# Fusing the two halves of the VectorE C-multiply and of the ScalarE state save in the Mamba scan, with new semaphore counts and a new unit split

A Trainium2 kernel in raw Bass, reviewed for correctness before it was run.

## The reference

~~~python
import numpy as np
import jax
import jax.numpy as jnp
def _softmax(x, axis=-1):
    return jax.nn.softmax(x, axis=axis)
def _gelu(x):
    return jax.nn.gelu(x, approximate=True)
def _silu(x):
    return jax.nn.silu(x)
def _sigmoid(x):
    return jax.nn.sigmoid(x)
def _layernorm(x, axis=-1, eps=1e-05):
    m = jnp.mean(x, axis=axis, keepdims=True)
    v = jnp.var(x, axis=axis, keepdims=True)
    return (x - m) / jnp.sqrt(v + eps)
def _scatter_add(tgt, idx, src, axis=0):
    return tgt.at[idx].add(src)
def _segment_sum(src, seg, n):
    return jax.ops.segment_sum(src, seg, n)
kernel_name = 'mk_adaln_d1_jaxref_r2_b91329'
def setup_inputs(seed: int=0):
    np.random.seed(seed)
    _w = jnp.asarray
    def _L0_attn_setup():
        import jax, jax.numpy as jnp
        import numpy as np
        from jax import lax
        D_MODEL = 512
        D_STATE = 16
        D_CONV = 4
        EXPAND = 2
        D_INNER = EXPAND * D_MODEL
        DT_RANK = (D_MODEL + 15) // 16
        BATCH, LENGTH = (2, 512)
        DT_MIN, DT_MAX = (0.001, 0.1)
        def silu(v):
            return v * jax.nn.sigmoid(v)
        key = jax.random.key(seed)
        ks = jax.random.split(key, 8)
        s = lambda n: 1.0 / np.sqrt(n)
        x = jax.random.normal(ks[0], (BATCH, LENGTH, D_MODEL), jnp.float32)
        W_in = jax.random.normal(ks[1], (2 * D_INNER, D_MODEL), jnp.float32) * s(D_MODEL)
        W_conv = jax.random.normal(ks[2], (D_INNER, 1, D_CONV), jnp.float32) * s(D_CONV)
        W_xproj = jax.random.normal(ks[3], (DT_RANK + 2 * D_STATE, D_INNER), jnp.float32) * s(D_INNER)
        dt_init_std = DT_RANK ** (-0.5)
        W_dt = jax.random.uniform(ks[4], (D_INNER, DT_RANK), jnp.float32, minval=-dt_init_std, maxval=dt_init_std)
        dt = jnp.exp(jax.random.uniform(ks[5], (D_INNER,), jnp.float32) * (np.log(DT_MAX) - np.log(DT_MIN)) + np.log(DT_MIN))
        dt = jnp.maximum(dt, dt_init_std)
        b_dt = dt + jnp.log(-jnp.expm1(-dt))
        A_log = jnp.log(jnp.broadcast_to(jnp.arange(1, D_STATE + 1, dtype=jnp.float32), (D_INNER, D_STATE)))
        D = jnp.ones((D_INNER,), jnp.float32)
        W_out = jax.random.normal(ks[6], (D_MODEL, D_INNER), jnp.float32) * s(D_INNER)
        return dict(x=x, W_in=W_in, W_conv=W_conv, W_xproj=W_xproj, W_dt=W_dt, b_dt=b_dt, A_log=A_log, D=D, W_out=W_out)
    _L0_attn_in = _L0_attn_setup()
    def _L0_ffn_setup():
        import jax, jax.numpy as jnp
        import numpy as np
        BLOCK = 16
        _GRID = jnp.array([0.0, 0.5, 1.0, 1.5, 2.0, 3.0, 4.0, 6.0], dtype=jnp.float32)
        _MID = jnp.array([0.25, 0.75, 1.25, 1.75, 2.5, 3.5, 5.0], dtype=jnp.float32)
        def fp4_quant_dequant(x):
            shape = x.shape
            xb = x.reshape(shape[:-1] + (shape[-1] // BLOCK, BLOCK))
            scale = jnp.max(jnp.abs(xb), axis=-1, keepdims=True) / 6.0
            scale = jnp.maximum(scale, jnp.float32(1e-12))
            xn = xb / scale
            idx = jnp.searchsorted(_MID, jnp.abs(xn))
            q = _GRID[idx] * jnp.sign(xn) * scale
            return q.reshape(shape)
        def fp4_linear(x, w):
            xq = fp4_quant_dequant(x)
            wq = fp4_quant_dequant(w)
            return jnp.einsum('bsk,nk->bsn', xq, wq)
        key = jax.random.key(seed)
        k1, k2, k3, k4 = jax.random.split(key, 4)
        H, I = (512, 1408)
        x = jax.random.normal(k1, (4, 2048, H), dtype=jnp.float32)
        w_gate = jax.random.normal(k2, (I, H), dtype=jnp.float32) * 0.02
        w_up = jax.random.normal(k3, (I, H), dtype=jnp.float32) * 0.02
        w_down = jax.random.normal(k4, (H, I), dtype=jnp.float32) * 0.02
        return {'x': x, 'w_gate': w_gate, 'w_up': w_up, 'w_down': w_down}
    _L0_ffn_in = _L0_ffn_setup()
    _L0_c = _w((lambda *s: np.random.randn(*s).astype(np.float32) * 0.05)(1, 512))
    _L0_wmod = _w((lambda *s: np.random.randn(*s).astype(np.float32) * 0.05)(512, 6 * 512) * 512 ** (-0.5))
    _d = {'L0_attn_x': _L0_attn_in['x'], 'L0_attn_W_in': _L0_attn_in['W_in'], 'L0_attn_W_conv': _L0_attn_in['W_conv'], 'L0_attn_W_xproj': _L0_attn_in['W_xproj'], 'L0_attn_W_dt': _L0_attn_in['W_dt'], 'L0_attn_b_dt': _L0_attn_in['b_dt'], 'L0_attn_A_log': _L0_attn_in['A_log'], 'L0_attn_D': _L0_attn_in['D'], 'L0_attn_W_out': _L0_attn_in['W_out'], 'L0_ffn_w_gate': _L0_ffn_in['w_gate'], 'L0_ffn_w_up': _L0_ffn_in['w_up'], 'L0_ffn_w_down': _L0_ffn_in['w_down'], 'L0_c': _L0_c, 'L0_wmod': _L0_wmod}
    _x0 = _d['L0_attn_x']
    _d['L0_attn_x'] = jax.random.normal(jax.random.fold_in(jax.random.key(seed), 1), (1, 8192, 512), dtype=_x0.dtype)
    del _x0
    return _d
def reference(L0_attn_x, L0_attn_W_in, L0_attn_W_conv, L0_attn_W_xproj, L0_attn_W_dt, L0_attn_b_dt, L0_attn_A_log, L0_attn_D, L0_attn_W_out, L0_ffn_w_gate, L0_ffn_w_up, L0_ffn_w_down, L0_c, L0_wmod):
    def _L0_attn_ref(x, W_in, W_conv, W_xproj, W_dt, b_dt, A_log, D, W_out):
        import jax, jax.numpy as jnp
        import numpy as np
        from jax import lax
        D_MODEL = 512
        D_STATE = 16
        D_CONV = 4
        EXPAND = 2
        D_INNER = EXPAND * D_MODEL
        DT_RANK = (D_MODEL + 15) // 16
        BATCH, LENGTH = (2, 512)
        DT_MIN, DT_MAX = (0.001, 0.1)
        def silu(v):
            return v * jax.nn.sigmoid(v)
        xz = x @ W_in.T
        xc, z = jnp.split(xz, 2, axis=-1)
        xc = lax.conv_general_dilated(xc.transpose(0, 2, 1), W_conv, window_strides=(1,), padding=[(D_CONV - 1, 0)], feature_group_count=D_INNER, dimension_numbers=('NCH', 'OIH', 'NCH')).transpose(0, 2, 1)
        xc = silu(xc)
        dbc = xc @ W_xproj.T
        dlt = dbc[..., :DT_RANK]
        Bm = dbc[..., DT_RANK:DT_RANK + D_STATE]
        Cm = dbc[..., DT_RANK + D_STATE:]
        delta = jax.nn.softplus(dlt @ W_dt.T + b_dt)
        A = -jnp.exp(A_log)
        deltaA = jnp.exp(delta[..., None] * A)
        deltaBx = delta[..., None] * Bm[:, :, None, :] * xc[..., None]
        def step(h, inp):
            dA, dBx, c = inp
            h = dA * h + dBx
            return (h, jnp.einsum('bdn,bn->bd', h, c))
        h0 = jnp.zeros((x.shape[0], D_INNER, D_STATE), xc.dtype)
        _, ys = lax.scan(step, h0, (deltaA.swapaxes(0, 1), deltaBx.swapaxes(0, 1), Cm.swapaxes(0, 1)))
        y = ys.swapaxes(0, 1) + xc * D
        y = y * silu(z)
        return y @ W_out.T
    def _L0_ffn_ref(x, w_gate, w_up, w_down):
        import jax, jax.numpy as jnp
        import numpy as np
        BLOCK = 16
        _GRID = jnp.array([0.0, 0.5, 1.0, 1.5, 2.0, 3.0, 4.0, 6.0], dtype=jnp.float32)
        _MID = jnp.array([0.25, 0.75, 1.25, 1.75, 2.5, 3.5, 5.0], dtype=jnp.float32)
        def fp4_quant_dequant(x):
            shape = x.shape
            xb = x.reshape(shape[:-1] + (shape[-1] // BLOCK, BLOCK))
            scale = jnp.max(jnp.abs(xb), axis=-1, keepdims=True) / 6.0
            scale = jnp.maximum(scale, jnp.float32(1e-12))
            xn = xb / scale
            idx = jnp.searchsorted(_MID, jnp.abs(xn))
            q = _GRID[idx] * jnp.sign(xn) * scale
            return q.reshape(shape)
        def fp4_linear(x, w):
            xq = fp4_quant_dequant(x)
            wq = fp4_quant_dequant(w)
            return jnp.einsum('bsk,nk->bsn', xq, wq)
        gate = fp4_linear(x, w_gate)
        y = fp4_linear(x, w_up)
        h = jax.nn.silu(gate) * y
        return fp4_linear(h, w_down)
    x = L0_attn_x
    mod = (_silu(L0_c) @ L0_wmod).reshape(L0_c.shape[0], 6, 1, -1)
    sa, ca, ga, sb, cb, gb = (mod[:, 0], mod[:, 1], mod[:, 2], mod[:, 3], mod[:, 4], mod[:, 5])
    ga = (2 * (ga >= 0) - 1) * jnp.maximum(jnp.abs(ga), 0.25)
    gb = (2 * (gb >= 0) - 1) * jnp.maximum(jnp.abs(gb), 0.25)
    h = _layernorm(x, axis=-1) * (1 + ca) + sa
    x = x + ga * _L0_attn_ref(h, L0_attn_W_in, L0_attn_W_conv, L0_attn_W_xproj, L0_attn_W_dt, L0_attn_b_dt, L0_attn_A_log, L0_attn_D, L0_attn_W_out)
    h = _layernorm(x, axis=-1) * (1 + cb) + sb
    x = x + gb * _L0_ffn_ref(h, L0_ffn_w_gate, L0_ffn_w_up, L0_ffn_w_down)
    return x
_drawn_inputs = setup_inputs
def setup_inputs(seed=0):
    import zlib
    import numpy as np
    out = dict(_drawn_inputs(seed))
    spreads = {'L0_attn_b_dt': (-1.6431779861450195, 0.6), 'L0_attn_D': (1.0, 0.6)}
    factors = {'L0_attn_W_dt': 2.744, 'L0_attn_A_log': 2.905, 'L0_ffn_w_gate': 2.704}
    for name, (base, spread) in spreads.items():
        noise = np.random.default_rng([zlib.crc32(name.encode()), seed]).standard_normal(out[name].shape)
        drawn = base * np.exp(spread * noise) if base else spread * noise
        out[name] = jnp.asarray(drawn.astype(out[name].dtype))
    for name, factor in factors.items():
        out[name] = (out[name] * factor).astype(out[name].dtype)
    return out
~~~

## The kernel before

This version passed the check below.

Parts that the change does not touch are left out, as marked.

~~~python
from contextlib import ExitStack
import concourse.bass as bass
from concourse import mybir
P = 128
F32 = mybir.dt.float32
F32R = mybir.dt.float32r
I32 = mybir.dt.int32
ALU = mybir.AluOpType
ACT = mybir.ActivationFunctionType
AX = mybir.AxisListType
LN_EPS = 1e-5
TILES = 4
T = TILES * P
SLOTS = 8
BC_RING = 4
WIN_RING = 4
UNITS = 64
PE_LAG = 3
POOL_LAG = 2
PARTS = 4
PREP_AT = 20
PART_J = 6
PART_AT = (54, 56, 58, 60)
PART_OUT_AT = (56, 58, 60, 62)
PART_BANK = (0, 1, 0, 1)
PART_ADD_AT = 3
FIRST_Z = {0: (1,), 2: (2,), 3: (3, 4)}
LATE_Z = (1, 2, 3, 4)
FIRST_WIN = {1: 13, 2: 14, 3: 15}
BANK = {
# ... lines 31 to 37 left out
PE_STEPS = {
# ... lines 39 to 51 left out
ACT_STEPS = {
# ... lines 53 to 68 left out
DVE_STEPS = {
# ... lines 70 to 73 left out
POOL_STEPS = {
    6: [("du", 1, 0)], 13: [("newton", 0, 1)], 21: [("du", 2, 0)], 46: [("du", 3, 0)], 60: [("du", 0, 1)],
}
WIN_ORDER = [("i", j) for j in range(8)] + [("z", j) for j in range(8)]
SP_STEPS = {
    0: [("load_xr", 3, -1), ("load_win", 14, 0)], 1: [("load_xr", 2, -1)], 6: [("load_win", 15, 0)],
    11: [("load_xr", 1, -1)], 14: [("load_win", 0, 1), ("save_x1", 0, -1)], 18: [("load_xr", 0, 0)],
    23: [("load_win", 1, 1)], 27: [("load_win", 2, 1)], 30: [("load_win", 3, 1)], 32: [("save_x1", 2, -1)],
    34: [("load_win", 4, 1), ("save_x1", 1, -1)], 42: [("load_win", 5, 1)], 43: [("load_win", 6, 1)],
    46: [("load_win", 7, 1)], 47: [("load_win", 8, 1)], 50: [("save_x1", 3, -1)],
    52: [("load_win", 9, 1), ("load_win", 10, 1), ("load_win", 11, 1)], 56: [("load_x", 0, 2)], 60: [("save_bc", 0, 1)],
    61: [("load_win", 12, 1)], 63: [("load_win", 13, 1)],
}
DVE_C = (
    2, 3, 4, 6, 8, 9, 11, 12, 14, 15, 16, 19, 20, 21, 22, 24, 26, 27, 29, 30, 31, 34, 35, 36, 38, 39, 41, 42, 43, 44,
    45, 47, 48, 51, 52, 53, 55, 57, 58, 59, 60, 61, 63,
)
class Chunk:
    def __init__(self, reg, off):
        self.reg, self.off, self.parity = reg, off, off % 2
    def shift(self, d):
        return Chunk(self.reg, self.off + d)
    def at(self, per, add=0):
        assert self.reg is None or per * self.off + add > 0
# ... lines 98 to 107 left out
def adaln_block(nc, x, w_in, w_conv, w_x, w_dt, b_dt, a_log, d_skip, w_out, w_gate, w_up, w_down, c_vec, w_mod, out):
    L, DM = x.shape
    NB = w_out.shape[1]
    DI = NB * P
    N = a_log.shape[2]
    KT = DM // P
    R = w_dt.shape[0]
    TAPS = w_conv.shape[2]
    DT_ROWS = 3 * R + 2
    PAIRS = NB // 2
    CH = L // T
    assert CH % 2 == 0 and CH >= 6 and PAIRS * N == UNITS and 2 * N == 32 and R == 32
    ITEMS = work_items()
    SHIFT = {(k, a): s for k, a, s, _ in ITEMS}
# ... lines 122 to 138 left out
    stored = nc.dram_tensor("x_after_mamba", (L, DM), F32, kind="Internal").ap()
    bc_rows = nc.dram_tensor("b_c_rows", (L // T * 2 * N, T), F32, kind="Internal").ap()
    mod_rows = nc.dram_tensor("ffn_modulation", (2, DM), F32, kind="Internal").ap()
    F = w_gate.shape[0]
    FT = F // P
    QB = 16
    NUDGE = 1.0 + 2.0 ** -22
    HALF_STEP = 1.5 * 2.0 ** 22
    EXPONENT = 0x7F800000
    OVER_TWO, TO_STEP = 0x40800000, 0x0B400000
    q_gate = nc.dram_tensor("gate_quantised", (F, DM), F32, kind="Internal").ap()
    q_up = nc.dram_tensor("up_quantised", (F, DM), F32, kind="Internal").ap()
    q_down = nc.dram_tensor("down_quantised", (DM, F), F32, kind="Internal").ap()
    assert FT % 2 == 1
    PREP = [[(w_gate, q_gate, 2 * i, 2, 0), (w_up, q_up, 2 * i, 2, 2 * DM)] for i in range(FT // 2)]
    PREP += [[(w_gate, q_gate, FT - 1, 1, 0), (w_up, q_up, FT - 1, 1, DM)]]
    PREP += [[(w_down, q_down, r, 1, 0)] for r in range(KT)]
    PREP_RING = SLOTS // 2 + 2
# ... lines 157 to 169 left out
    with keep:
        def exists_tile(t):
            return t.reg is not None or 0 <= t.off < L // P
        def sem(name, stack=keep):
            return stack.enter_context(nc.semaphore(name))
        ident = keep.enter_context(nc.sbuf_tensor("ident", [P, P], F32))
        eps = keep.enter_context(nc.sbuf_tensor("eps", [P, 1], F32))
        one = keep.enter_context(nc.sbuf_tensor("one", [P, 1], F32))
        coef = keep.enter_context(nc.sbuf_tensor("coef", [P, 2], F32))
        xt = keep.enter_context(nc.sbuf_tensor("xt", [P, TILES, DM], F32))
        late = keep.enter_context(ExitStack())
        def sb_late(name, shape):
            return late.enter_context(nc.sbuf_tensor(name, shape, F32, side="right"))
# ... lines 183 to 189 left out
        prep_loaded = [sem(f"prep_loaded{i}") for i in range(PREP_RING)]
        prep_saved = [sem(f"prep_saved{i}") for i in range(len(PREP))]
        EARLY_ROWS = 4
        early_rows = [buf[:, 2 * i:2 * i + 2, :].rearrange("p a d -> p (a d)") for buf in (xt, h_t) for i in range(2)]
# ... lines 194 to 198 left out
        with mamba:
            def sb(name, shape, dt=F32, stack=mamba):
                return stack.enter_context(nc.sbuf_tensor(name, shape, dt))
# ... lines 202 to 217 left out
            du = sb("du", [P, 2, 2, T])
            slot = sb("slot", [P, SLOTS, 2, T])
            b_row = sb("b_row", [P, BC_RING, T])
            c_row = sb("c_row", [P, BC_RING, T])
            bc_out = sb("bc_out", [2 * N, T])
            dt_parts = sb("dt_parts", [DT_ROWS, T], F32R)
            state = sb("state", [P, NB, N])
            ln_total = sb("ln_total", [P, TILES])
            ln_neg = sb("ln_neg", [P, TILES])
# ... lines 227 to 259 left out
            VECTORS = (("mix", 2, du[:, :, :, :].rearrange("p a b t -> p (a b) t")),
                       ("gate", 5, delta[:, :, :, :].rearrange("p a b t -> p (a b) t")),
                       ("scale", 4, c_row[:, :, :]), ("shift", 3, xr[:, :, :]))
            win_loaded = [sem(f"win_loaded{i}") for i in range(WIN_RING)]
            vec_loaded = [sem(f"vec_loaded{i}") for i in range(len(VECTORS))]
            prep_quant = sem("prep_quant")
            def load_vector(sp, i):
# ... lines 267 to 271 left out
            with setup:
# ... lines 273 to 280 left out
                row_ps = setup.enter_context(nc.psum_tensor("row_ps", [P, 2, DM], F32))
                cols_ps = setup.enter_context(nc.psum_tensor("cols_ps", [P, 2, KT], F32))
                s = lambda name: sem(f"first_{name}", setup)
                c_loaded, rest_loaded = s("c_loaded"), s("rest_loaded")
                mod_loaded = [s(f"mod_loaded{i}") for i in range(2)]
                x_first, split, ones_ready = s("x_first"), s("split"), s("ones_ready")
# ... lines 287 to 289 left out
                LOADS = [(c_loaded, c_in[:, :], c_vec), (x_first, taps[:, :, :], w_conv),
                         (x_first, xt[:, :, :], x[0:T, :].rearrange("(s p) d -> p s d", p=P))]
                LOADS += [(mod_loaded[i], wmod[i], w_mod[:, :, i * DM:(i + 1) * DM]) for i in range(2)]
                REST = [(rate[:, :, :], a_log), (wx[:, :, :], w_x), (dskip[:, :], d_skip)]
# ... lines 294 to 296 left out
                with nc.Block() as block:
# ... lines 298 to 322 left out
                    def _(act):
                        act.wait_ge(c_loaded, 16)
                        act.activation(c_act[:, :], c_in[:, :], ACT.Silu).then_inc(c_ready, 1)
                        act.preload_act_table_set("natural_log_exp_and_others")
# ... lines 327 to 342 left out
                        act.activation(ln_a[:, :], ln_r0[:, :], ACT.Square).then_inc(first_ln, 1)
                        act.wait_ge(rest_loaded, 16 * len(REST))
                        act.activation(rate[:, :, :], rate[:, :, :], ACT.Exp).then_inc(a_exp, 1)
                        act.wait_ge(row_done, 1)
# ... lines 347 to 369 left out
                    def _(dve):
# ... lines 371 to 385 left out
                        dve.tensor_scalar(rate[:, :, :], rate[:, :, :], -1.0, -1e-20, ALU.mult, ALU.min)
                        dve.wait_ge(rest_loaded, 16 * len(REST))
                        dve.tensor_copy(wdt[:, :], wdt_raw).then_inc(split, 1)
                        dve.wait_ge(split, 3)
# ... lines 390 to 394 left out
            ps = lambda name, shape: mamba.enter_context(nc.psum_tensor(name, shape, F32))
            decays_ps = ps("decays", [P, 2, 2, T])
            decay = [decays_ps[:, k, :, :] for k in range(2)]
            y_ps = [ps(f"y_ps{i}", [P, TILES, P]) for i in range(2)]
            work_ps = [ps(f"work_ps{i}", [P, T]) for i in range(2)]
            bank_ready = [sem(f"bank_ready{i}") for i in range(2)]
            bank_free = [sem(f"bank_free{i}") for i in range(2)]
            b_loaded = [sem(f"b_loaded{i}") for i in range(BC_RING)]
            c_loaded = [sem(f"c_loaded{i}") for i in range(BC_RING)]
            c_row_used = [sem(f"c_row_used{i}") for i in range(BC_RING)]
            xr_loaded = [sem(f"xr_loaded{i}") for i in range(TILES)]
            yt_ready = [sem(f"yt_ready{i}") for i in range(2)]
            xr_saved = [sem(f"xr_saved{i}") for i in range(TILES)]
            wout_loaded, rows_done, rows_out, col_done, col_out, own, mix_row, wout_done, mod_saved = (
                sem("wout_loaded"), sem("rows_done"), sem("rows_out"), sem("col_done"), sem("col_out"),
                sem("own"), sem("mix_row"), sem("wout_done"), sem("mod_saved"))
            prep_scales, prep_scaled, prep_rounding, prep_rounded = (
                sem("prep_scales"), sem("prep_scaled"), sem("prep_rounding"), sem("prep_rounded"))
            names = ("x_loaded bc_ready bc_saved cleared ln_ready seed_ready ln_chain xn_ready halo_ready "
                     "xc_ready zs_ready dt_ready "
                     "u_ready ub_ready decay_ready scan_done half_used state_saved "
                     "sum_done xd_ready rows_seen part_done part_out").split()
            S = {n: sem(n) for n in names}
            last_h = [(k, a) for k, a, _, _ in ITEMS if k == "h"][-1]
            def exists(c):
                return c.reg is not None or 0 <= c.off < CH
            def after_scans(step, c):
                return step in ("o", "residual", "save_x1") and c.reg is None and c.off == CH - 1
            def ahead_of_loop(step, c):
                return step in ("ln_sum", "ln_square", "seed", "newton", "ln_apply") and c.reg is None and c.off == 0
            def steps(table, c, pos):
                return [(step, arg, c.shift(d)) for step, arg, d in table.get(pos, ())
                        if exists(c.shift(d)) and not after_scans(step, c.shift(d)) and not ahead_of_loop(step, c.shift(d))]
            def piece_done(kind, arg, c):
                b = BANK[kind, arg]
                return bank_ready[b], uses(kind, arg, c) + 1
            def piece_read(kind, arg, c):
                b = BANK[kind, arg]
                return bank_free[b], uses(kind, arg, c) + 1
            def last_pieces(kind):
                order = [(k, a) for k, a, _, _ in ITEMS if k == kind]
                first = {(k, a): s for k, a, s, _ in ITEMS}
                order.sort(key=lambda ka: -first[ka])
                return {BANK[ka]: ka for ka in order}
            def half_used(u, c):
                return c.at(len(DVE_C), sum(v <= u for v in DVE_C))
            def c_done(u, c):
                return c_row_used[u % BC_RING], c.at(UNITS // BC_RING, u // BC_RING + 1)
            def two(row):
                return row.unsqueeze(1).to_broadcast((P, 2, T))
            def back(c, v):
                return (v, c) if v >= 0 else (v + UNITS, c.shift(-1))
            def forth(c, v):
                return (v, c) if v < UNITS else (v - UNITS, c.shift(1))
            def all_chunks(eng, body):
                for c in range(-1, CH + 1):
                    body(Chunk(None, c))
            def ring_loaded(sems, c, u):
                per = UNITS // len(sems)
                return sems[u % len(sems)], c.at(16 * per, 16 * (u // len(sems) + 1))
            SP_SAVES = {5: (0,), 7: (1,), 9: (2,), 10: (3,), 11: (4,)}
            POOL_SAVES = range(5, len(PREP))
            LAST = len(PREP) - 1
            WOUT_AT = (3, 4, 5, 6)
            with nc.Block() as block:
                @block.sync
                def _(sp):
# ... lines 462 to 478 left out
                    def load_win(i, c):
                        kind, j = WIN_ORDER[i]
                        slot_i = i % WIN_RING
                        before, cb = (i - WIN_RING, c) if i >= WIN_RING else (i - WIN_RING + len(WIN_ORDER), c.shift(-1))
                        if exists(cb):
                            wait(sp, *piece_done(*WIN_ORDER[before], cb))
                        block_i = j + (NB if kind == "z" else 0)
# ... lines 486 to 492 left out
                    def load_b(u, c):
                        src = row(u % N, c)
                        if u == 0:
                            wait(sp, S["bc_saved"], c.at(16, 16))
                            sp.sem_inc(S["rows_seen"], 1)
                        wait(sp, S["ub_ready"], c.at(UNITS, u - BC_RING + 1))
                        sp.dma_start(b_row[:, u % BC_RING, :], src).then_inc(b_loaded[u % BC_RING], 16)
                    def load_c(u, c):
                        src = row(N + u % N, c)
                        v, cc = back(c, u - BC_RING)
                        if exists(cc):
                            wait(sp, *c_done(v, cc))
                        elif u == 0:
                            sp.wait_ge(rows_done, 3)
                        sp.dma_start(c_row[:, u % BC_RING, :], src).then_inc(c_loaded[u % BC_RING], 16)
                    def turn_over(i):
                        if i in SP_SAVES:
                            for r in SP_SAVES[i]:
                                prep_save(sp, r)
                                if r + PREP_RING < len(PREP):
                                    sp.wait_ge(prep_saved[r], 16 * len(PREP[r]))
                                    prep_load(sp, r + PREP_RING)
                    HAVE = {"load_x": load_x, "load_xr": load_xr, "save_x1": save_x1, "load_win": load_win, "save_bc": save_bc}
                    def body(c):
                        for pos in range(UNITS):
                            v, cc = forth(c, pos + 2)
                            if exists(cc):
                                load_b(v, cc)
                            v, cc = forth(c, pos + 1)
                            if exists(cc):
                                load_c(v, cc)
                            if c.reg is None and c.off == 0 and pos in FIRST_WIN:
# ... lines 525 to 537 left out
                    for g in range(2, PREP_RING):
                        prep_load(sp, g)
                    for i in range(2, len(VECTORS)):
                        load_vector(sp, i)
                    sp.dma_start(wout[:, :, :], w_out).then_inc(wout_loaded, 16)
# ... lines 543 to 548 left out
                def _(pool):
                    def du_of(p, c):
                        wait(pool, S["xc_ready"], c.at(1, 1))
                        for j in (2 * p, 2 * p + 1):
                            wait(pool, *piece_read("d", j, c))
                        wait(pool, S["ub_ready"], c.at(UNITS, N * (p - 1)))
                        pool.tensor_tensor(du[:, p % 2, :, :], delta[:, p % 2, :, :], xc[c.parity][:, 2 * p:2 * p + 2, :],
                                           ALU.mult).then_inc(S["u_ready"], 1)
                    def newton(_, c):
                        def chain(op, i):
# ... lines 559 to 590 left out
                    HAVE = {"du": du_of, "newton": newton}
                    def times_b(u, c):
                        p, n = divmod(u, N)
                        if c.reg is None and c.off == 0 and u in range(0, SLOTS, 2):
                            g = PREP_RING + u // 2
                            pool.wait_ge(prep_saved[g], 16 * len(PREP[g]))
                        wait(pool, S["sum_done"], c.at(UNITS, u - SLOTS + 1))
                        wait(pool, *ring_loaded(b_loaded, c, u))
                        if n == 0:
                            wait(pool, S["u_ready"], c.at(PAIRS, p + 1))
                        pool.tensor_tensor(slot[:, u % SLOTS, :, :], du[:, p % 2, :, :],
                                           two(b_row[:, u % BC_RING, :]), ALU.mult).then_inc(S["ub_ready"], 1)
                    def times_c(u, c):
                        h = slot[:, u % SLOTS, :, :]
                        wait(pool, S["state_saved"], c.at(2 * UNITS, 2 * u + 2))
                        wait(pool, *ring_loaded(c_loaded, c, u))
                        pool.tensor_tensor(h, h, two(c_row[:, u % BC_RING, :]), ALU.mult).then_inc(c_row_used[u % BC_RING], 1)
                    def body(c):
                        for pos in range(UNITS):
                            if exists(c):
                                times_b(pos, c)
                            v, cc = back(c, pos - POOL_LAG)
                            if exists(cc) and v not in DVE_C:
                                times_c(v, cc)
                            for step, arg, cc in steps(POOL_STEPS, c, pos):
                                HAVE[step](arg, cc)
# ... lines 617 to 622 left out
                            if c.reg is None and c.off == CH and pos == PART_ADD_AT:
                                pool.wait_ge(S["part_out"], TILES)
                                for s in range(TILES):
                                    pool.wait_ge(xr_loaded[s], 16 * CH)
                                    pool.tensor_tensor(xr[:, s, :], xr[:, s, :], win[:, s, :, :].rearrange("p k q -> p (k q)"), ALU.add)
                    pool.memset(state[:, :, :], 0.0).then_inc(S["cleared"], 1)
                    pool.memset(halo[:, :, :], 0.0).then_inc(S["cleared"], 1)
                    pool.wait_ge(S["cleared"], 3)
                    all_chunks(pool, body)
                @block.scalar
                def _(act):
# ... lines 634 to 661 left out
                    def in_out(j, c):
                        b = BANK["i", j]
                        r = raw[:, j % 2, :]
                        if j >= 2:
                            wait(act, *piece_done("c", j - 2, c))
                        elif c.reg is not None or c.off > 0:
                            wait(act, *piece_done("c", NB - 2 + j, c.shift(-1)))
                        act.activation(r[:, 0:TAPS - 1], halo[:, j, :], ACT.Copy).then_inc(S["halo_ready"], 1)
# ... lines 670 to 683 left out
                    def z_out(j, c):
                        b = BANK["z", j]
                        if c.reg is not None or c.off > 0:
                            wait(act, *piece_read("y", j, c.shift(-1)))
                        elif j == 0:
                            for g in (SLOTS // 2, SLOTS // 2 + 1):
                                act.wait_ge(prep_saved[g], 16 * len(PREP[g]))
                        wait(act, *piece_done("z", j, c))
                        act.activation(zs[:, j, :], work_ps[b][:, :], ACT.Copy).then_inc(bank_free[b], 1)
# ... lines 693 to 713 left out
                    def softplus(p, c):
                        for j in (2 * p, 2 * p + 1):
                            wait(act, *piece_done("d", j, c))
                        wait(act, S["u_ready"], c.at(PAIRS, p - 1))
                        wait(act, S["decay_ready"], c.at(2 * UNITS, 2 * N * (p - 1)))
                        for i in range(2):
                            b = BANK["d", 2 * p + i]
                            act.activation(delta[:, p % 2, i, :], work_ps[b][:, :], ACT.Softplus).then_inc(bank_free[b], 1)
                        act.preload_act_table_set("natural_log_exp_and_others")
                    def y_out(j, c):
                        wait(act, S["sum_done"], c.at(UNITS, N * (j // 2 + 1)))
                        if j >= 2:
                            wait(act, *piece_read("y", j - 2, c))
                        elif c.reg is not None or c.off > 0:
                            wait(act, *piece_read("y", NB - 2 + j, c.shift(-1)))
                        act.activation(y_t[:, j % 2, :, :], y_ps[j % 2][:, :, :], ACT.Copy).then_inc(yt_ready[j % 2], 1)
# ... lines 730 to 737 left out
                    def skip_out(j, c):
                        wait(act, S["xc_ready"], c.at(1, 1))
                        wait(act, S["sum_done"], c.at(UNITS, N * (j // 2 - 1) + 1))
                        act.activation(xd[:, j % 2, :], xc[c.parity][:, j, :], ACT.Copy, scale=dskip[:, j:j + 1]).then_inc(S["xd_ready"], 1)
                    def row_out(i):
# ... lines 743 to 745 left out
                        if name == "gate":
                            act.activation(gate_row, src, ACT.Copy).then_inc(rows_out, 1)
                        elif name == "shift":
                            act.activation(ffn_rows[:, 0, :], src, ACT.Copy).then_inc(rows_out, 1)
                        elif name == "scale":
                            act.activation(ffn_rows[:, 1, :], src, ACT.Identity, bias=one[:, 0:1]).then_inc(rows_out, 1)
                        else:
                            act.activation(mix_mag, src, ACT.Abs, scale=2.0)
                            act.activation(mix_raw, src, ACT.Copy).then_inc(rows_out, 1)
                    HAVE = {"ln_sum": ln_sum, "ln_square": ln_square, "seed": seed, "ln_apply": ln_apply, "h_out": h_out, "in_out": in_out, "conv_out": conv_out,
                            "z_out": z_out, "silu_x": silu_x, "silu_z": silu_z, "x_out": x_out, "softplus": softplus,
                            "y_out": y_out, "xd": skip_out, "residual": residual}
                    def save_state(u, i, c):
                        p, n = divmod(u, N)
                        if u in DVE_C:
                            wait(act, *((S["half_used"], half_used(u, c)) if i == 0 else c_done(u, c)))
                            act.activation(state[:, 2 * p + i, n:n + 1], decay[u % 2][:, i, T - 1:T], ACT.Copy).then_inc(S["state_saved"], 1)
                        elif i == 0:
                            wait(act, S["scan_done"], c.at(2 * UNITS, 2 * u + 2))
                            act.activation(state[:, 2 * p:2 * p + 2, n], slot[:, u % SLOTS, :, T - 1], ACT.Copy).then_inc(S["state_saved"], 2)
                    def decays(u, i, c):
                        p, n = divmod(u, N)
                        v, cc = back(c, u - 2)
                        if u == 0 and i == 0 and c.reg is None and c.off == 0:
                            act.wait_ge(prep_rounded, len(PREP))
                        if n == 0:
                            wait(act, *piece_read("d", 2 * p + i, c))
                        if exists(cc) and v in DVE_C:
                            wait(act, S["state_saved"], c.at(2 * UNITS, 2 * (u - 2) + i + 1))
                        act.activation(decay[u % 2][:, i, :], delta[:, p % 2, i, :], ACT.Exp,
                                       scale=rate[:, 2 * p + i, n:n + 1]).then_inc(S["decay_ready"], 1)
                    def body(c):
                        for pos in range(UNITS):
                            v, cc = back(c, pos - 2)
                            saving = exists(cc) and (exists(c) or pos < 2)
                            for i in range(2):
                                if saving:
                                    save_state(v, i, cc)
                                if exists(c):
                                    decays(pos, i, c)
                            first = c.reg is None and c.off == 0
                            late = [("z_out", j, c) for j in FIRST_Z.get(pos, ())] if first else []
                            for step, arg, cc in late + steps(ACT_STEPS, c, pos):
                                if (step, cc.reg, cc.off) == ("z_out", None, 0) and arg in LATE_Z and (step, arg, cc) not in late:
                                    continue
                                HAVE[step](arg, cc)
                                if cc.reg is None and cc.off == 0:
                                    if (step, arg) == last_h_out:
                                        row_out(0)
                                    elif (step, arg) == ("conv_out", 1):
                                        row_out(1)
                                    elif (step, arg) == ("softplus", 0):
                                        row_out(2)
                                    elif (step, arg) == ("z_out", 2):
                                        row_out(3)
                            if c.reg is None and c.off == CH - 1 and pos in PART_OUT_AT:
# ... lines 802 to 807 left out
                def _(dve):
# ... lines 809 to 878 left out
                        prep_of(LAST)
                    def prep_between(step, arg):
                        if step == "x_low":
                            prep_round(LAST - 1)
                            prep_round(LAST)
                    HAVE = {"x_low": x_low, "gate": gate}
                    def scan(u, i, c):
                        p, n = divmod(u, N)
                        if n == 0 and i == 0:
                            wait(dve, S["state_saved"], c.at(2 * UNITS, 2 * (N * (p + 1) - UNITS)))
                        wait(dve, S["decay_ready"], c.at(2 * UNITS, 2 * u + i + 1))
                        if i == 0:
                            wait(dve, S["ub_ready"], c.at(UNITS, u + 1))
                        d, h = decay[u % 2][:, i, :], slot[:, u % SLOTS, i, :]
                        dve.tensor_tensor_scan(d if u in DVE_C else h, d, h, state[:, 2 * p + i, n:n + 1],
                                               ALU.mult, ALU.add).then_inc(S["scan_done"], 1)
                    def times_c(u, i, c):
                        if i == 0:
                            wait(dve, *ring_loaded(c_loaded, c, u))
                        wait(dve, S["scan_done"], c.at(2 * UNITS, 2 * u + i + 1))
                        op = dve.tensor_tensor(slot[:, u % SLOTS, i, :], decay[u % 2][:, i, :], c_row[:, u % BC_RING, :], ALU.mult)
                        if i == 0:
                            op.then_inc(S["half_used"], 1)
                        else:
                            op.then_inc(c_row_used[u % BC_RING], 1)
                    def body(c):
                        for pos in range(UNITS):
                            if exists(c):
                                scan(pos, 0, c)
                                scan(pos, 1, c)
                            for step, arg, cc in steps(DVE_STEPS, c, (pos, 0)):
                                HAVE[step](arg, cc)
                                if cc.reg is None and cc.off == 0:
                                    prep_between(step, arg)
                            if exists(c) and pos in DVE_C:
                                times_c(pos, 0, c)
                                times_c(pos, 1, c)
                            for step, arg, cc in steps(DVE_STEPS, c, (pos, 1)):
                                HAVE[step](arg, cc)
                                if cc.reg is None and cc.off == 0:
                                    prep_between(step, arg)
                            if c.reg is None and c.off == -1 and pos == PREP_AT:
                                prepare()
                    dve.tensor_copy(dt_parts[3 * R:, :], one[3 * R:DT_ROWS, :].to_broadcast((2, T))).then_inc(S["cleared"], 1)
                    dve.wait_ge(S["cleared"], 3)
                    all_chunks(dve, body)
                @block.tensor
                def _(pe):
# ... lines 927 to 936 left out
                    def in_mm(kind):
                        def run(j, c):
# ... lines 939 to 942 left out
                            wait(pe, win_loaded[i % WIN_RING],
                                 c.at(16 * len(WIN_ORDER) // WIN_RING, 16 * (i // WIN_RING + 1)))
                            b, dst = take(kind, j, c)
                            for k in range(KT):
# ... lines 947 to 997 left out
                    HAVE = {"h": h_turn, "i": in_mm("i"), "z": in_mm("z"), "c": conv_mm, "x": x_mm, "d": dt_mm, "y": y_turn, "o": proj_mm}
                    def sum_states(u, c):
                        p, n = divmod(u, N)
                        if u == 0 and c.reg is None and c.off == 0:
                            pe.wait_ge(prep_scales, 5 * len(PREP))
                            pe.wait_ge(rows_out, 4)
                        if n == 0:
                            wait(pe, S["xd_ready"], c.at(NB, 2 * p + 2))
                            for i in range(2):
                                wait(pe, yt_ready[i], c.at(PAIRS, p))
                                for s in range(TILES):
                                    pe.matmul(y_ps[i][:, s, :], xd[:, i, s * P:(s + 1) * P], ident[:, :],
                                              is_transpose=True, start=(s == 0), stop=False, skip_group_check=True)
                        wait(pe, *c_done(u, c))
                        for i in range(2):
                            for s in range(TILES):
                                op = pe.matmul(y_ps[i][:, s, :], slot[:, u % SLOTS, i, s * P:(s + 1) * P], ident[:, :],
                                               is_transpose=True, start=False,
                                               stop=(n == N - 1 and s == TILES - 1), skip_group_check=True)
                        op.then_inc(S["sum_done"], 1)
                    def body(c):
                        for pos in range(UNITS):
                            v, cc = back(c, pos - PE_LAG)
                            if exists(cc):
                                sum_states(v, cc)
                            for step, arg, cc in steps(PE_STEPS, c, pos):
# ... lines 1024 to 1026 left out
                                if cc.reg is None and cc.off == 0:
                                    if (step, arg) == last_h:
                                        row_mm(0)
                                    elif (step, arg) == ("c", 1):
                                        row_mm(1)
                                    elif (step, arg) == ("c", 3):
                                        gate_columns()
                                    elif (step, arg) == ("d", 1):
                                        row_mm(2)
                                    elif (step, arg) == ("z", 1):
                                        row_mm(3)
                            if c.reg is None and c.off == CH - 1 and pos in PART_AT:
# ... lines 1039 to 1055 left out
        HB, XB = F // QB, DM // QB
        NT = L // P
        CUTS = [(0, 512), (512, 512), (1024, F - 1024)]
        GROUPS = [[("gate", r, 0), ("up", r, DM)] for r in range(FT)]
        GROUPS += [[("down", r, 0)] for r in range(KT)]
        ffn = ExitStack()
        with ffn:
            def sb(name, shape, dt=F32, side=None):
                return ffn.enter_context(nc.sbuf_tensor(name, shape, dt, side=side))
# ... lines 1065 to 1088 left out
            gate_ps = [ffn.enter_context(nc.psum_tensor(f"gate_ps{i}", [P, 512], F32)) for i in range(2)]
            up_ps = [ffn.enter_context(nc.psum_tensor(f"up_ps{i}", [P, 512], F32)) for i in range(2)]
            turn_ps = [ffn.enter_context(nc.psum_tensor(f"turn_ps{i}", [P, 4, P], F32)) for i in range(3)]
            down_ps = ffn.enter_context(nc.psum_tensor("down_ps", [P, 512], F32))
# ... lines 1093 to 1098 left out
            DOWN_AFTER = (6, 7, 5, 9)
            turn_w = [turn_ps[1][:, :, :], turn_ps[2][:, :, :], down_ps[:, :].rearrange("p (a b) -> p a b", b=P)]
            late_ps = [gate_ps[0], up_ps[0], gate_ps[1], up_ps[1]]
            LATE_STEPS = NB - PART_J + 1
# ... lines 1103 to 1107 left out
            UPPER = len([p for p in pieces if p[2] != "down"])
# ... lines 1109 to 1189 left out
            S = {n: sem("f_" + n, ffn) for n in names}
# ... lines 1191 to 1193 left out
            NC = len(CUTS)
            TURNS = [(0, 4), (4, 4), (8, FT - 8)]
            FIRST = [Chunk(None, t) for t in range(2)]
            X_AT = 14
            GATE_AT = 20
            LN_OPS = 10
# ... lines 1200 to 1205 left out
            END = Chunk(None, NT - 1)
            end_chain = sem("f_end_chain", ffn)
            END_OPS = 10
# ... lines 1209 to 1221 left out
            with nc.Block() as block:
# ... lines 1223 to 1334 left out
                def _(pool):
                    pool.wait_ge(rows_loaded, 32)
                    def body(t):
                        ahead, before = t.shift(2), t.shift(-1)
                        if exists_tile(before) and not closes(before):
                            if before.reg is None and before.off == 0:
                                pool.wait_ge(w_turned, len(pieces))
                            wait(pool, S["hq_chain"], before.at(3, 3))
                            wait(pool, S["h_turned"], before.at(3))
# ... lines 1344 to 1478 left out
                def _(pe):
# ... lines 1480 to 1550 left out
                    def body(t):
# ... lines 1552 to 1555 left out
                        if opens(before):
                            pe.wait_ge(w_lo, len(pieces))
                        if closes(before):
                            end_turn(2)
# ... lines 1560 to 1574 left out
def kernel(**inputs):
# ... lines 1576 to 1580 left out
    DM = f["L0_attn_x"].shape[2]
    R = f["L0_attn_W_dt"].shape[1]
# ... lines 1583 to 1603 left out
    for name, a in arrays.items():
        feed[f"in_{name}"] = a
        args[name] = nc.dram_tensor(f"in_{name}", a.shape, mybir.dt.from_np(a.dtype), kind="ExternalInput").ap()
    out = nc.dram_tensor("out_0", arrays["x"].shape, F32, kind="ExternalOutput").ap()
# ... lines 1608 to 1611 left out
~~~

## The change

The change cuts the instruction count per scan unit. VectorE multiplies both halves of a unit by the C row in one `tensor_tensor`, and ScalarE saves both final states in one `activation` as soon as both scans are done. `state_saved` then counts one per unit and `half_used` goes away. The decay buffer is protected by a wait on `c_done` before `decays` overwrites it. With the cheaper multiply, VectorE also takes over unit 1 from GpSimd.

~~~diff
--- before.py
+++ after.py
@@ -84,9 +84,9 @@
     52: [("load_win", 9, 1), ("load_win", 10, 1), ("load_win", 11, 1)], 56: [("load_x", 0, 2)], 60: [("save_bc", 0, 1)],
     61: [("load_win", 12, 1)], 63: [("load_win", 13, 1)],
 }
 DVE_C = (
-    2, 3, 4, 6, 8, 9, 11, 12, 14, 15, 16, 19, 20, 21, 22, 24, 26, 27, 29, 30, 31, 34, 35, 36, 38, 39, 41, 42, 43, 44,
+    1, 2, 3, 4, 6, 8, 9, 11, 12, 14, 15, 16, 19, 20, 21, 22, 24, 26, 27, 29, 30, 31, 34, 35, 36, 38, 39, 41, 42, 43, 44,
     45, 47, 48, 51, 52, 53, 55, 57, 58, 59, 60, 61, 63,
 )
 class Chunk:
     def __init__(self, reg, off):
@@ -411,9 +411,9 @@
             prep_scales, prep_scaled, prep_rounding, prep_rounded = (
                 sem("prep_scales"), sem("prep_scaled"), sem("prep_rounding"), sem("prep_rounded"))
             names = ("x_loaded bc_ready bc_saved cleared ln_ready seed_ready ln_chain xn_ready halo_ready "
                      "xc_ready zs_ready dt_ready "
-                     "u_ready ub_ready decay_ready scan_done half_used state_saved "
+                     "u_ready ub_ready decay_ready scan_done state_saved "
                      "sum_done xd_ready rows_seen part_done part_out").split()
             S = {n: sem(n) for n in names}
             last_h = [(k, a) for k, a, _, _ in ITEMS if k == "h"][-1]
             def exists(c):
@@ -435,10 +435,8 @@
                 order = [(k, a) for k, a, _, _ in ITEMS if k == kind]
                 first = {(k, a): s for k, a, s, _ in ITEMS}
                 order.sort(key=lambda ka: -first[ka])
                 return {BANK[ka]: ka for ka in order}
-            def half_used(u, c):
-                return c.at(len(DVE_C), sum(v <= u for v in DVE_C))
             def c_done(u, c):
                 return c_row_used[u % BC_RING], c.at(UNITS // BC_RING, u // BC_RING + 1)
             def two(row):
                 return row.unsqueeze(1).to_broadcast((P, 2, T))
@@ -601,9 +599,9 @@
                         pool.tensor_tensor(slot[:, u % SLOTS, :, :], du[:, p % 2, :, :],
                                            two(b_row[:, u % BC_RING, :]), ALU.mult).then_inc(S["ub_ready"], 1)
                     def times_c(u, c):
                         h = slot[:, u % SLOTS, :, :]
-                        wait(pool, S["state_saved"], c.at(2 * UNITS, 2 * u + 2))
+                        wait(pool, S["state_saved"], c.at(UNITS, u + 1))
                         wait(pool, *ring_loaded(c_loaded, c, u))
                         pool.tensor_tensor(h, h, two(c_row[:, u % BC_RING, :]), ALU.mult).then_inc(c_row_used[u % BC_RING], 1)
                     def body(c):
                         for pos in range(UNITS):
@@ -754,35 +752,33 @@
                             act.activation(mix_raw, src, ACT.Copy).then_inc(rows_out, 1)
                     HAVE = {"ln_sum": ln_sum, "ln_square": ln_square, "seed": seed, "ln_apply": ln_apply, "h_out": h_out, "in_out": in_out, "conv_out": conv_out,
                             "z_out": z_out, "silu_x": silu_x, "silu_z": silu_z, "x_out": x_out, "softplus": softplus,
                             "y_out": y_out, "xd": skip_out, "residual": residual}
-                    def save_state(u, i, c):
+                    def save_state(u, c):
                         p, n = divmod(u, N)
-                        if u in DVE_C:
-                            wait(act, *((S["half_used"], half_used(u, c)) if i == 0 else c_done(u, c)))
-                            act.activation(state[:, 2 * p + i, n:n + 1], decay[u % 2][:, i, T - 1:T], ACT.Copy).then_inc(S["state_saved"], 1)
-                        elif i == 0:
-                            wait(act, S["scan_done"], c.at(2 * UNITS, 2 * u + 2))
-                            act.activation(state[:, 2 * p:2 * p + 2, n], slot[:, u % SLOTS, :, T - 1], ACT.Copy).then_inc(S["state_saved"], 2)
+                        h = decay[u % 2] if u in DVE_C else slot[:, u % SLOTS, :, :]
+                        wait(act, S["scan_done"], c.at(2 * UNITS, 2 * u + 2))
+                        act.activation(state[:, 2 * p:2 * p + 2, n], h[:, :, T - 1], ACT.Copy).then_inc(S["state_saved"], 1)
                     def decays(u, i, c):
                         p, n = divmod(u, N)
                         v, cc = back(c, u - 2)
                         if u == 0 and i == 0 and c.reg is None and c.off == 0:
                             act.wait_ge(prep_rounded, len(PREP))
                         if n == 0:
                             wait(act, *piece_read("d", 2 * p + i, c))
-                        if exists(cc) and v in DVE_C:
-                            wait(act, S["state_saved"], c.at(2 * UNITS, 2 * (u - 2) + i + 1))
+                        if exists(cc) and v in DVE_C and i == 0:
+                            wait(act, S["state_saved"], c.at(UNITS, u - 1))
+                            wait(act, *c_done(v, cc))
                         act.activation(decay[u % 2][:, i, :], delta[:, p % 2, i, :], ACT.Exp,
                                        scale=rate[:, 2 * p + i, n:n + 1]).then_inc(S["decay_ready"], 1)
                     def body(c):
                         for pos in range(UNITS):
                             v, cc = back(c, pos - 2)
                             saving = exists(cc) and (exists(c) or pos < 2)
-                            for i in range(2):
-                                if saving:
-                                    save_state(v, i, cc)
-                                if exists(c):
+                            if saving:
+                                save_state(v, cc)
+                            if exists(c):
+                                for i in range(2):
                                     decays(pos, i, c)
                             first = c.reg is None and c.off == 0
                             late = [("z_out", j, c) for j in FIRST_Z.get(pos, ())] if first else []
                             for step, arg, cc in late + steps(ACT_STEPS, c, pos):
@@ -884,24 +880,20 @@
                     HAVE = {"x_low": x_low, "gate": gate}
                     def scan(u, i, c):
                         p, n = divmod(u, N)
                         if n == 0 and i == 0:
-                            wait(dve, S["state_saved"], c.at(2 * UNITS, 2 * (N * (p + 1) - UNITS)))
+                            wait(dve, S["state_saved"], c.at(UNITS, N * (p + 1) - UNITS))
                         wait(dve, S["decay_ready"], c.at(2 * UNITS, 2 * u + i + 1))
                         if i == 0:
                             wait(dve, S["ub_ready"], c.at(UNITS, u + 1))
                         d, h = decay[u % 2][:, i, :], slot[:, u % SLOTS, i, :]
                         dve.tensor_tensor_scan(d if u in DVE_C else h, d, h, state[:, 2 * p + i, n:n + 1],
                                                ALU.mult, ALU.add).then_inc(S["scan_done"], 1)
-                    def times_c(u, i, c):
-                        if i == 0:
-                            wait(dve, *ring_loaded(c_loaded, c, u))
-                        wait(dve, S["scan_done"], c.at(2 * UNITS, 2 * u + i + 1))
-                        op = dve.tensor_tensor(slot[:, u % SLOTS, i, :], decay[u % 2][:, i, :], c_row[:, u % BC_RING, :], ALU.mult)
-                        if i == 0:
-                            op.then_inc(S["half_used"], 1)
-                        else:
-                            op.then_inc(c_row_used[u % BC_RING], 1)
+                    def times_c(u, c):
+                        wait(dve, *ring_loaded(c_loaded, c, u))
+                        wait(dve, S["scan_done"], c.at(2 * UNITS, 2 * u + 2))
+                        dve.tensor_tensor(slot[:, u % SLOTS, :, :], decay[u % 2], two(c_row[:, u % BC_RING, :]),
+                                          ALU.mult).then_inc(c_row_used[u % BC_RING], 1)
                     def body(c):
                         for pos in range(UNITS):
                             if exists(c):
                                 scan(pos, 0, c)
@@ -910,10 +902,9 @@
                                 HAVE[step](arg, cc)
                                 if cc.reg is None and cc.off == 0:
                                     prep_between(step, arg)
                             if exists(c) and pos in DVE_C:
-                                times_c(pos, 0, c)
-                                times_c(pos, 1, c)
+                                times_c(pos, c)
                             for step, arg, cc in steps(DVE_STEPS, c, (pos, 1)):
                                 HAVE[step](arg, cc)
                                 if cc.reg is None and cc.off == 0:
                                     prep_between(step, arg)
~~~

## The check

The check is the build for the chip, then a run in the instruction-level simulator with its race detector on. The run must end, and the outputs must be finite and agree with the reference within bounds. The ways it can end:

A. it passes
B. a data race: two accesses to the same memory (SBUF, PSUM or DRAM) that nothing orders, a PSUM bank conflict among them
C. a semaphore race: a wait that different increments can meet, or an increment or clear that is not ordered with a wait and can change what the wait sees
D. deadlock or hang: instructions wait on each other for ever, whether the build finds the cycle, the simulator stops, or the run times out
E. NaN or inf turns up in an output or on the way
F. wrong values: finite, but they differ from the reference by more than the check allows
G. a read of memory that was never written or still holds another tile's data, or an access out of bounds
H. the build refuses the kernel: no space, an operand or instruction that the hardware rules do not allow, or a check of the builder such as low-precision accumulation
I. the chip stops the program with an error

## The review, before the run

**Decay PSUM, the riskiest buffer.** `decays_ps` is `[P, 2, 2, T]` with T = 512 in fp32. Each half `decay[k][:, i, :]` is therefore 2 KiB, exactly one bank, and a unit owns two banks.

For a unit u in `DVE_C`, the accesses to those two banks are:
- ScalarE `decays(u, i)` writes them.
- VectorE `scan(u, i)` reads and overwrites them in place.
- VectorE `times_c(u)` reads both.
- ScalarE `save_state(u)` reads column T-1 of both.
- ScalarE `decays(u+2, i)` writes them again.

Scan after decays is ordered by `decay_ready` at 2u+i+1. The overwrite by `decays(u+2)` is ordered by `state_saved` at u-1 (in the waiting unit's numbering) and by `c_done(v, cc)`, so no value is lost.

The pair that remains is `save_state(u)` against `times_c(u)`. The first now waits only for `S["scan_done"], c.at(2 * UNITS, 2 * u + 2)`. The second waits for the same count and for its C row. Neither waits for the other: `times_c` on VectorE has no `state_saved` wait, and `c_done` is waited for only after the save, in `decays`.

Take u = 2 in chunk 0. When `scan_done` reaches 6, ScalarE may read `decay[0][:, :, 511]` while VectorE streams all of `decay[0]`. These are the same two banks on all 128 partitions, from two engines, with no ordering. It recurs for all 44 units of `DVE_C` in every chunk.

Both accesses are reads, so the bytes cannot become stale. PSUM, however, forbids this too. The Trainium skill's PSUM page says a ScalarE read beside a VectorE read in one bank and quadrant is a collision, even at different columns, and gives wrong data.

The old code excluded it. It saved half 0 only after `half_used` and half 1 only after `c_done`, one bank at a time. Here lies the least trust. Passing would need a detector that ignores read against read in a bank.

**`state_saved` counts.** There is one increment per unit and each unit is saved once; units 62 and 63 of the last chunk are saved at positions 0 and 1 of c = CH.
- GpSimd waits u+1, which is right.
- `scan` waits 64·off + 16(p+1) - 64, which is the previous chunk's pair p.
- `decays` waits u-1 = (u-2)+1. At u = 1 this is 64·off, which is unit 63 of the previous chunk.

All are consistent, and only ScalarE increments the semaphore.

**`c_row_used`.** There is still one increment per unit. `load_c(u+4)` waits for `c_done(u)`, so increments from GpSimd and VectorE on one ring semaphore cannot swap. Unit 1 moves cleanly: `v not in DVE_C` drops it from GpSimd and VectorE adds it.

**Deadlock.** `decays(u+2)` waiting on `times_c(u)` existed before through `save_state`. For unit 1 it is new: ScalarE at position 3 waits for VectorE at position 1. That multiply needs `c_loaded[1]`, which SP issues at position 0 behind `rows_done` 3, and both scans of unit 1. The VectorE steps at position 1 are not visible, so a small risk stays.

**Slot.** `times_c` overwrites both halves after `scan_done` 2u+2. PE reads after `c_done`, and `times_b` refills after `sum_done` u-7. For GpSimd units the save still precedes the in-place multiply.

**State.** The save writes after both scans of the unit have read their initial values. Safe.

**Shapes and operands.** `h[:, :, T - 1]` is `[P, 2]` for the PSUM and the SBUF source, matching `state[:, 2 * p:2 * p + 2, n]`. The multiply takes one PSUM input and one broadcast SBUF input of `[P, 2, T]`. One read spanning two banks is allowed on trn2.

**Numerics and initialisation.** The arithmetic per element is unchanged, and nothing new is read before it is written.

Chances: A 0.31, B 0.58, C 0.02, D 0.04, E 0.01, F 0.01, G 0.01, H 0.01, I 0.01.

Forecast: B

## The result

The version failed with a data race.

~~~text
PsumBankConflict: PSUM bank conflict (core 0): Activation READ(decays) and the earlier DVE READ(decays) both use PSUM bank 2, partitions 0-31, and nothing orders them: the earlier instruction is DVE instruction #131 and engine Activation is only synchronized with DVE instructions through #130. Two engines may not access one 2048-byte PSUM bank within the same 32-partition quadrant at the same time, reads included and whether or not their bytes overlap (here partitions 0-127 on DVE and 0-127 on Activation): the bank is one single-ported RAM per partition and the hardware does not arbitrate. On trn2 the NEFF runs to completion and NRT reports TRAINIUM_NC_ERROR_TYPE_PSUM_COLLISION (NRT_EXEC_COMPLETED_WITH_ERR, code 1004), a colliding read can return corrupted data and a colliding Activation or DVE write is mostly dropped; measured for every pairing of a PE write, an Activation read or write and a DVE read or write in one block, clean across quadrants and across banks. Order the two with a semaphore wait, or put them on different banks. (neuron-cc's scheduler fences such pairs, in a pass concourse does not run; Tile serializes the accesses to each PSUM bank.)
Prior Instruction I-19215 : DVE TensorTensor wait:S[scan_done]>=4 out=[dt.float32@slot_set+1024:[[8192, 128], [1, 1024]]] in=[dt.float32@decays_set+1024:[[2048, 128], [1, 1024]], dt.float32@c_row_set+512:[[2048, 128], [0, 2], [1, 512]]] op=AluOpType.mult  update:S[c_row_used1]++1
Current Instruction I-9949 : ACT Activation wait:S[scan_done]>=4 out=[dt.float32@state_set+1:[[128, 128], [16, 2]]] in=[dt.float32@decays_set+1535:[[2048, 128], [512, 2]], 0, 1, 0] func=ActivationFunctionType.Copy  update:S[state_saved]++1
~~~

## The repair

A later version passed the same check. Against the failing version:

~~~diff
--- before.py
+++ after.py
@@ -750,30 +750,29 @@
                         else:
                             act.activation(mix_mag, src, ACT.Abs, scale=2.0)
                             act.activation(mix_raw, src, ACT.Copy).then_inc(rows_out, 1)
                     HAVE = {"ln_sum": ln_sum, "ln_square": ln_square, "seed": seed, "ln_apply": ln_apply, "h_out": h_out, "in_out": in_out, "conv_out": conv_out,
                             "z_out": z_out, "silu_x": silu_x, "silu_z": silu_z, "x_out": x_out, "softplus": softplus,
                             "y_out": y_out, "xd": skip_out, "residual": residual}
                     def save_state(u, c):
                         p, n = divmod(u, N)
                         h = decay[u % 2] if u in DVE_C else slot[:, u % SLOTS, :, :]
-                        wait(act, S["scan_done"], c.at(2 * UNITS, 2 * u + 2))
+                        wait(act, *(c_done(u, c) if u in DVE_C else (S["scan_done"], c.at(2 * UNITS, 2 * u + 2))))
                         act.activation(state[:, 2 * p:2 * p + 2, n], h[:, :, T - 1], ACT.Copy).then_inc(S["state_saved"], 1)
                     def decays(u, i, c):
                         p, n = divmod(u, N)
                         v, cc = back(c, u - 2)
                         if u == 0 and i == 0 and c.reg is None and c.off == 0:
                             act.wait_ge(prep_rounded, len(PREP))
                         if n == 0:
                             wait(act, *piece_read("d", 2 * p + i, c))
                         if exists(cc) and v in DVE_C and i == 0:
                             wait(act, S["state_saved"], c.at(UNITS, u - 1))
-                            wait(act, *c_done(v, cc))
                         act.activation(decay[u % 2][:, i, :], delta[:, p % 2, i, :], ACT.Exp,
                                        scale=rate[:, 2 * p + i, n:n + 1]).then_inc(S["decay_ready"], 1)
                     def body(c):
                         for pos in range(UNITS):
                             v, cc = back(c, pos - 2)
                             saving = exists(cc) and (exists(c) or pos < 2)
                             if saving:
                                 save_state(v, cc)
                             if exists(c):
~~~

## Which parts matter

Each of these was run through the same check:

- only the part of the repair at lines 759 to 759 (from `wait(act, S["scan_done"], c.at(2 * UNITS, 2 * u + 2))`) of the failing version: passed the check
- only the part of the repair at lines 770 to 770 (from `wait(act, *c_done(v, cc))`) of the failing version: failed with a data race, as before

## Why

**The fault.** Two lines now read the same PSUM banks from two engines, and both wait for the same event. On ScalarE, `save_state` waits with `wait(act, S["scan_done"], c.at(2 * UNITS, 2 * u + 2))` and then reads `h[:, :, T - 1]`, where `h` is `decay[u % 2]` for a unit in `DVE_C`. On VectorE, `times_c` waits with `wait(dve, S["scan_done"], c.at(2 * UNITS, 2 * u + 2))` and for its C row, then reads all of `decay[u % 2]`. Neither waits for the other.

**Which unit the message shows.**
- The multiply reads `decays_set+1024`. Each `decay[k]` is 2 × 512 fp32, so this is `decay[1]`.
- Its C row is at `c_row_set+512`, which is ring slot 1, and it raises `c_row_used1`.
- The save writes `state_set+1`, which is pair 0 and n = 1. It reads `decays_set+1535`, which is 1024 + 511, the last column of half 0. Its second element is 512 further on, the last column of half 1.
- Both instructions wait for `scan_done` at 4, which is 2·1 + 2 with chunk offset 0.

So this is unit 1 of chunk 0, the first unit in the new `DVE_C`. One half is 512 × 4 = 2048 bytes, a whole bank. `decay[1]` starts at byte 4096 of the tensor, which agrees with the reported bank 2 if `decays` starts at bank 0.

**Why nothing orders the pair.** `scan_done` at 4 says that both scans of unit 1 have ended. It says nothing of the multiply, which follows them in VectorE's stream. The message puts this as ScalarE being synchronised only through DVE instruction #130 while the multiply is #131. The wait `wait(act, *c_done(v, cc))` does depend on the multiply, but it stands in `decays`. In `body`, `save_state(v, cc)` is called before `decays(pos, i, c)`, so that wait comes after the read it would have to protect.

**Why the earlier version was clean.** It saved half 0 after `half_used` and half 1 after `c_done`. Each half is its own bank, so for a unit in `DVE_C` the save entered a bank only after VectorE's multiply had left it. The fused save waits for `scan_done` in place of both, and that removed the order; the repair keeps the fused save without `half_used`.

**The repair.** The line in `save_state` becomes a choice: `c_done(u, c) if u in DVE_C`, otherwise the old `scan_done` wait. For unit 1 of chunk 0 this is `c_row_used[1]` at 1, and the multiply itself raises that count. ScalarE therefore reads after VectorE has finished that multiply. The scans are still covered, because the multiply waited for them. This is a real order between the engines and not a silencing of the check.

That part alone passed. Removing `wait(act, *c_done(v, cc))` from `decays` alone failed with a data race as before, so the removal cures nothing. Once the first part is in place the wait is redundant: `decays` waits for `state_saved`, and that save has already waited for `c_done`. Units outside `DVE_C` keep `scan_done`, since their save reads `slot` in SBUF.

**What the evidence does not settle.** The message names only unit 1 and bank 2. By the code the same pair arises in bank 3 and for every unit in `DVE_C`. Leaving unit 1 on GpSimd would by the code only move the first report to a later unit; not run. The text of the failure with only the second part is not shown.

## On a chip

Yes, where the two reads overlap in time. The Trainium skill's page "PSUM — Partial Sum Buffer" reports that a ScalarE read beside a VectorE read in one bank and quadrant raises a collision error, with status 1004, and mostly returns wrong data, a smaller share of it for smaller footprints; a wrong saved state would start the next chunk's scan, and a wrong read by the multiply would go into the current output. How often these two would overlap here is not shown.

## The review in hindsight

The review found the fault and chose the right letter. The deciding step was "Neither waits for the other", joined with the placing of `c_done`: it "is waited for only after the save, in `decays`". It then did not stop at "Both accesses are reads", but applied the rule that one quadrant of a bank admits only one engine at a time, reads included.

The worked example, "Take u = 2 in chunk 0. When `scan_done` reaches 6", is a true instance but not the first one. The change itself puts unit 1 at the head of `DVE_C`, so the first conflict comes at `scan_done` 4 on `decay[1]`, which is what the tool reported. The review had counted 44 units with unit 1 among them, and could have started there.

## What to carry to other kernels

When two instructions on different engines start from the same semaphore count, check whether they touch the same PSUM bank, even if both only read. When per-half instructions are fused, ask what each half's wait was keeping apart; separate waits per half may have been the bank-by-bank hand-over. A wait on the consumer's completion protects only what follows it in the engine's stream, so it must stand before the first access to the bank that nothing else orders with the consumer, and not merely before the overwrite.
